# A change to a kernel

A Trainium2 kernel in raw Bass for eight cores. Each change is traced through the code before it is run; then its result is given, and at the end why.

## The inputs

From the reference program:

~~~python
kernel_name = 'mk_adj_resnorm_d1_adj_r2_12a254'
_drawn_inputs = setup_inputs
def setup_inputs(seed: int=0):
    np.random.seed(seed)
    _w = jnp.asarray
    def _rec_inputs():
        import jax
        import jax.numpy as jnp
        _gk = jax.random.key(seed)
        x = 7.22e-05 + 1 * jax.random.normal(jax.random.fold_in(_gk, 1), (4096, 512), jnp.float32)
        _a = jax.random.bernoulli(jax.random.fold_in(_gk, 2), 0.00195312, (4096, 4096))
        _a = jnp.logical_or(_a, jnp.swapaxes(_a, -1, -2))
        _a = jnp.logical_or(_a, jnp.eye(4096, dtype=bool))
        _af = _a.astype(jnp.float32)
        adj = _af
        return (x, adj)
    x, adj = _rec_inputs()
    def _L0_gnn_setup():
        import jax, jax.numpy as jnp
        import numpy as np
        N = 4096
        D = 512
        key = jax.random.key(seed)
        ks = jax.random.split(key, 13)
        w_scale = 1.0 / np.sqrt(D)
        inp = {'query': jax.random.normal(ks[0], (N, D), dtype=jnp.float32), 'key': jax.random.normal(ks[1], (N, D), dtype=jnp.float32), 'value': jax.random.normal(ks[2], (N, D), dtype=jnp.float32), 'adj_matrix': jax.random.randint(ks[3], (N, N), 0, 2).astype(jnp.float32), 'Wq': jax.random.normal(ks[4], (D, D), dtype=jnp.float32) * w_scale, 'bq': jax.random.normal(ks[5], (D,), dtype=jnp.float32) * 0.01, 'Wk': jax.random.normal(ks[6], (D, D), dtype=jnp.float32) * w_scale, 'bk': jax.random.normal(ks[7], (D,), dtype=jnp.float32) * 0.01, 'Wv': jax.random.normal(ks[8], (D, D), dtype=jnp.float32) * w_scale, 'bv': jax.random.normal(ks[9], (D,), dtype=jnp.float32) * 0.01, 'Wm': jax.random.normal(ks[10], (D, D), dtype=jnp.float32) * w_scale, 'bm': jax.random.normal(ks[11], (D,), dtype=jnp.float32) * 0.01}
        return inp
    _L0_gnn_all = _L0_gnn_setup()
    _L0_gnn_in = {k: v for k, v in _L0_gnn_all.items() if k in ('key', 'value', 'Wq', 'bq', 'Wk', 'bk', 'Wv', 'bv', 'Wm', 'bm')}
    del _L0_gnn_all
    return {'x': x, 'adj': adj, 'L0_gnn_key': _L0_gnn_in['key'], 'L0_gnn_value': _L0_gnn_in['value'], 'L0_gnn_Wq': _L0_gnn_in['Wq'], 'L0_gnn_bq': _L0_gnn_in['bq'], 'L0_gnn_Wk': _L0_gnn_in['Wk'], 'L0_gnn_bk': _L0_gnn_in['bk'], 'L0_gnn_Wv': _L0_gnn_in['Wv'], 'L0_gnn_bv': _L0_gnn_in['bv'], 'L0_gnn_Wm': _L0_gnn_in['Wm'], 'L0_gnn_bm': _L0_gnn_in['bm']}
def setup_inputs(seed=0):
    import zlib
    import numpy as np
    out = dict(_drawn_inputs(seed))
    spreads = {}
    factors = {'L0_gnn_bq': 64.0, 'L0_gnn_bk': 64.0, 'L0_gnn_bv': 6.107, 'L0_gnn_bm': 5.687}
    for name, (base, spread) in spreads.items():
        noise = np.random.default_rng([zlib.crc32(name.encode()), seed]).standard_normal(out[name].shape)
        drawn = base * np.exp(spread * noise) if base else spread * noise
        out[name] = jnp.asarray(drawn.astype(out[name].dtype))
    for name, factor in factors.items():
        out[name] = (out[name] * factor).astype(out[name].dtype)
    return out
~~~

## The kernel

This version passes the check below.

~~~python
from contextlib import ExitStack
import concourse.bass as bass
from concourse import mybir
ALU = mybir.AluOpType
ACT = mybir.ActivationFunctionType
AX = mybir.AxisListType
F32 = mybir.dt.float32
F32R = mybir.dt.float32r
ADD_PARTITIONS = bass.bass_isa.ReduceOp.add
CORES = 8
P = 128
N = 4096
D = 512
ROWS = N // CORES
G = ROWS // P
C = D // P
W = 512
PIECES = W // P
NB = N // W
KT = N // P
PAIR = 2
PAIRS = KT // PAIR
BLOCK_PAIRS = PIECES // PAIR
SCORE_UNITS = [(PAIR * u, PAIR) for u in range(PAIRS - 1)] + [(KT - 2, 1), (KT - 1, 1)]
VALUE_UNITS = [(0, 1), (1, 1)] + [(PAIR * u, PAIR) for u in range(1, PAIRS)]
VALUE_FIRST = {first: w for w, (first, _) in enumerate(VALUE_UNITS)}
MASK = 1e9
SCALE = 1.0 / float(N) ** 0.5 / MASK
CUT = 1e-5 / MASK
EPS = 1e-5
SLOTS = 3
WM = 2
WV = NB + 1
V0 = WV + 1
ITEMS = V0 + NB
START = 3
ADJ_SLOTS = 2
BANKS = 8
P_RING = 4
MAGS = 2
WARM_FLAT, WARM_UP = 2, 10
TURN_AT, SPREAD_AT = (2, 1), (2, 3)
TURN_BANK, TOP_BANK = 0, 1
WVM_BANKS = (4, 5, 6, 7)
O_BANKS = (0, 2, 3, 4)
WHOLE, HALVES = slice(0, D), (slice(0, D // 2), slice(D // 2, D))
OUT_PARTS = [(0, WHOLE, 7), (1, WHOLE, 1), (2, WHOLE, 6), (3, HALVES[0], 5), (3, HALVES[1], 0)]
STATS, EPS_TUPLE = 6, 3
STAT_WIDTH = 2 * STATS + EPS_TUPLE
EPS_AT = (STATS, STATS, STATS, 2 * STATS)
WVM_SPLITS = {3: 1, 12: 2, 13: 3}
BM_UNIT, X_UNIT = 3, 8
def gnn_attention(nc, xw, x, adj, Wk, Wv, WmT, keyT, value, biases, bm, ident_in, out):
    x_t = x.rearrange("(g p) d -> p g d", p=P)
    out_t = out.rearrange("(g p) d -> p g d", p=P)
    wv_t, wm_t = (w.rearrange("(c p) d -> p c d", p=P) for w in (Wv, WmT))
    value_t = value.rearrange("(b k p) d -> b p k d", k=PIECES, p=P)
    with ExitStack() as ctx:
        def sb(name, shape, dt=F32, where=ctx):
            return where.enter_context(nc.sbuf_tensor(name, [P] + shape, dt))
        def sem(name):
            return ctx.enter_context(nc.semaphore(name))
        bank = ctx.enter_context(nc.psum_tensor("bank", [P, BANKS, W], F32))
        ident = sb("ident", [P])
        ratio, noise = sb("ratio", [P]), sb("noise", [P])
        bias_c = sb("bias_c", [3, C])
        bk_scaled, bq_bk = sb("bk_scaled", [C]), sb("bq_bk", [C])
        bq_bk_sum = sb("bq_bk_sum", [1])
        min_col = sb("min_col", [G])
        rinv = sb("rinv", [G])
        stats, mean_var = sb("stats", [G, STAT_WIDTH]), sb("mean_var", [G, 2])
        minus_half, rs, shift = (sb(n, [G]) for n in ("minus_half", "rs", "shift"))
        raw = [sb(f"raw{k}", [PIECES, W]) for k in range(SLOTS)]
        hi = [sb(f"hi{k}", [PIECES, W], F32R) for k in range(SLOTS)]
        lo = [sb(f"lo{k}", [PIECES, W], F32R) for k in range(SLOTS)]
        mag = sb("mag", [MAGS, PAIR, ROWS])
        with ExitStack() as score_phase:
            qp_h, qp_l = (sb(n, [C, ROWS], F32R, score_phase) for n in ("qp_h", "qp_l"))
            adj_s = sb("adj_s", [ADJ_SLOTS, PIECES, ROWS], F32, score_phase)
            minima = sb("minima", [PAIR, ROWS], F32, score_phase)
            r_rows = sb("r_rows", [ROWS], F32, score_phase)
        o_h, o_l = sb("o_h", [C, ROWS], F32R), sb("o_l", [C, ROWS], F32R)
        wvm_h, wvm_l = sb("wvm_h", [C, D], F32R), sb("wvm_l", [C, D], F32R)
        sums = sb("sums", [PAIR, ROWS])
        bm_row = sb("bm_row", [D])
        with ExitStack() as early:
            wk_s = sb("wk_s", [C, D], F32, early)
            wk_h, wk_l = (sb(n, [C, D], F32R, early) for n in ("wk_h", "wk_l"))
            xw_s = sb("xw_s", [C, ROWS + D], F32, early)
            xt_s, wq_s = xw_s[:, :, 0:ROWS], xw_s[:, :, ROWS:]
            wq_h, wq_l = (sb(n, [C, D], F32R, early) for n in ("wq_h", "wq_l"))
            xt_h, xt_l = (sb(n, [C, ROWS], F32R, early) for n in ("xt_h", "xt_l"))
            q_h, q_l = (sb(n, [C, ROWS], F32R, early) for n in ("q_h", "q_l"))
            q_bk = sb("q_bk", [C, ROWS], F32, early)
        p_h, p_l = sb("p_h", [P_RING, ROWS], F32R), sb("p_l", [P_RING, ROWS], F32R)
        with ExitStack() as before_y:
            wm_h = sb("wm_h", [C, D], F32R, before_y)
        y = sb("y", [G, D])
        wm_l = sb("wm_l", [C, D], F32R)
        vb, vb_rows = sb("vb", [D]), sb("vb_rows", [D])
        row_sum = sums[:, 1]
        t_s = sb("t_s", [KT, ROWS])
        xt0_in, wq0_in = sem("xt0_in"), sem("wq0_in")
        xw_in = [sem(f"xw_in{c}") for c in range(1, C)]
        wk_in = [sem(f"wk_in{c}") for c in range(C)]
        bias_in, bm_in, ident_in_sem, x_in = sem("bias_in"), sem("bm_in"), sem("ident_in"), sem("x_in")
        block_in = [sem(f"block_in{k}") for k in range(SLOTS)]
        adj_in = [sem(f"adj_in{k}") for k in range(ADJ_SLOTS)]
        out_stored, last_stored = sem("out_stored"), sem("last_stored")
        xt_hi, xt_lo = sem("xt_hi"), sem("xt_lo")
        wq_hi, wq_lo = sem("wq_hi"), sem("wq_lo")
        wk_hi, wk_lo = sem("wk_hi"), sem("wk_lo")
        piece_hi, piece_lo = sem("piece_hi"), sem("piece_lo")
        noise_set = sem("noise_set")
        q_done, q_hi, q_lo = sem("q_done"), sem("q_hi"), sem("q_lo")
        qp_done, qp_hi, qp_lo = sem("qp_done"), sem("qp_hi"), sem("qp_lo")
        bias_op, q_bk_done = sem("bias_op"), sem("q_bk_done")
        r_done, seeded = sem("r_done"), sem("seeded")
        scored, weighted = sem("scored"), sem("weighted")
        mag_done, masked = sem("mag_done"), sem("masked")
        min_part, min_turned, min_done = sem("min_part"), sem("min_turned"), sem("min_done")
        min_spread = sem("min_spread")
        wvm_done, wvm_hi, wvm_lo = sem("wvm_done"), sem("wvm_hi"), sem("wvm_lo")
        vb_part = sem("vb_part")
        vb_spread, xb_done = sem("vb_spread"), sem("xb_done")
        shifted, exp_done = sem("shifted"), sem("exp_done")
        ph_done, pl_done, pv_done = sem("ph_done"), sem("pl_done"), sem("pv_done")
        summed, row_sums, rinv_done = sem("summed"), sem("row_sums"), sem("rinv_done")
        own_sums = sem("own_sums")
        o_done, o_hi, o_lo = sem("o_done"), sem("o_hi"), sem("o_lo")
        projected, y_done, stats_done = sem("projected"), sem("y_done"), sem("stats_done")
        var_ready, half_set, eps_set = sem("var_ready"), sem("half_set"), sem("eps_set")
        root_done, shift_ready = sem("root_done"), sem("shift_ready")
        scaled, normed = sem("scaled"), sem("normed")
        block = ctx.enter_context(nc.Block())
        def ring(item):
            return item if item < WM else item - 1
        def parts(item):
            return (wm_h, wm_l) if item == WM else (hi[ring(item) % SLOTS], lo[ring(item) % SLOTS])
        def key_item(b):
            return b if b < WM else b + 1
        def consumed(place):
            if place < NB:
                return scored, PIECES * (place + 1)
            if place == NB:
                return wvm_done, C
            return pv_done, PIECES * (place - NB)
        @block.sync
        def _(sp):
            def load_block(item):
                if item >= SLOTS:
                    sp.wait_ge(piece_lo, BLOCK_PAIRS * (item - SLOTS + 1))
                if item == WM + SLOTS:
                    sp.wait_ge(vb_part, C)
                src = (wm_t if item == WM else keyT[ring(item)] if item < WV else wv_t if item == WV
                       else value_t[item - V0])
                sp.dma_start(raw[item % SLOTS][:], src).then_inc(block_in[item % SLOTS], 16)
            def load_adj(b):
                if b >= ADJ_SLOTS:
                    sp.wait_ge(weighted, BLOCK_PAIRS * (b - ADJ_SLOTS + 1))
                sp.dma_start(adj_s[:, b % ADJ_SLOTS], adj[b]).then_inc(adj_in[b % ADJ_SLOTS], 16)
            sp.dma_start(xt_s[:, 0], xw[0][:, 0:ROWS]).then_inc(xt0_in, 16)
            sp.dma_start(wq_s[:, 0], xw[0][:, ROWS:]).then_inc(wq0_in, 16)
            for c in range(1, C):
                sp.dma_start(xw_s[:, c], xw[c]).then_inc(xw_in[c - 1], 16)
            sp.dma_start(bias_c[:], biases).then_inc(bias_in, 16)
            for c in range(C):
                sp.dma_start(wk_s[:, c], Wk[c * P:(c + 1) * P]).then_inc(wk_in[c], 16)
            for item in range(START):
                load_block(item)
            load_adj(0)
            sp.dma_start(ident[:], ident_in).then_inc(ident_in_sem, 16)
            load_adj(1)
            for item in range(START, 2 * START):
                load_block(item)
            for b in range(NB):
                if b + ADJ_SLOTS < NB:
                    load_adj(b + ADJ_SLOTS)
                load_block(b + 2 * START)
            sp.wait_ge(seeded, PAIRS)
            sp.dma_start(bm_row[0:1], bm).then_inc(bm_in, 16)
            sp.wait_ge(wvm_done, C)
            sp.dma_start(y[:], x_t).then_inc(x_in, 16)
            for item in range(NB + 2 * START, ITEMS):
                load_block(item)
            for g in range(G - 1):
                sp.wait_ge(normed, g + 1)
                sp.dma_start(out_t[:, g], y[:, g]).then_inc(out_stored, 16)
            sp.wait_ge(scaled, 1)
            sp.dma_start(out_t[:, G - 1, HALVES[0]], y[:, G - 1, HALVES[0]]).then_inc(out_stored, 16)
            sp.wait_ge(out_stored, 16 * G)
            sp.wait_ge(last_stored, 16)
        @block.tensor
        def _(pe):
            def times(dst, a, b, start, stop):
                (ah, al), (bh, bl) = a, b
                pe.matmul(dst, ah, bh, start=start, stop=False, skip_group_check=True)
                pe.matmul(dst, ah, bl, start=False, stop=False, skip_group_check=True)
                return pe.matmul(dst, al, bh, start=False, stop=stop, skip_group_check=True)
            def cols(k):
                return slice(k * P, (k + 1) * P)
            ones = nc.const_aps.tensor(1.0, [P, P], F32)
            for _ in range(WARM_FLAT):
                pe.matmul(bank[:, 0, 0:P], ones, ones, start=True, stop=True)
            pe.wait_ge(noise_set, 2)
            for _ in range(WARM_UP):
                pe.matmul(bank[:, 0, 0:P], noise[:], noise[:], start=True, stop=True)
            for c in range(C):
                if c < C - 1:
                    pe.wait_ge(xt_hi, c + 1)
                    for o in range(C):
                        pe.wait_ge(wq_hi, c + 1)
                        pe.matmul(bank[:, 4 + o], wq_h[:, c, cols(o)], xt_h[:, c], start=c == 0, stop=False,
                                  skip_group_check=True)
                    pe.wait_ge(xt_lo, c + 1)
                    for o in range(C):
                        pe.matmul(bank[:, 4 + o], wq_h[:, c, cols(o)], xt_l[:, c], start=False, stop=False,
                                  skip_group_check=True)
                    pe.wait_ge(wq_lo, c + 1)
                    for o in range(C):
                        pe.matmul(bank[:, 4 + o], wq_l[:, c, cols(o)], xt_h[:, c], start=False, stop=False,
                                  skip_group_check=True)
                else:
                    pe.wait_ge(xt_lo, c + 1)
                    pe.wait_ge(wq_lo, c + 1)
                    for o in range(C):
                        times(bank[:, 4 + o], (wq_h[:, c, cols(o)], wq_l[:, c, cols(o)]), (xt_h[:, c], xt_l[:, c]),
                              False, True).then_inc(q_done, 1)
            for o in range(C):
                pe.wait_ge(wk_lo, o + 1)
                pe.wait_ge(q_lo, o + 1)
                for d in range(C):
                    mm = times(bank[:, d], (wk_h[:, o, cols(d)], wk_l[:, o, cols(d)]),
                               (q_h[:, o], q_l[:, o]), o == 0, o == C - 1)
                    if o == C - 1:
                        mm.then_inc(qp_done, 1)
            for kt in range(KT):
                b, piece = divmod(kt, PIECES)
                k_h, k_l = parts(key_item(b))
                if kt % PAIR == 0:
                    pe.wait_ge(seeded, kt // PAIR + 1)
                if kt % PIECES == 0:
                    pe.wait_ge(piece_lo, BLOCK_PAIRS * (key_item(b) + 1))
                for c in range(C):
                    if kt == 0:
                        pe.wait_ge(qp_lo, c + 1)
                    mm = times(bank[:, (kt + 4) % BANKS], (k_h[:, c, cols(piece)], k_l[:, c, cols(piece)]),
                               (qp_h[:, c], qp_l[:, c]), False, c == C - 1)
                mm.then_inc(scored, 1)
            pe.wait_ge(ident_in_sem, 16)
            wv_h, wv_l = parts(WV)
            for i in range(C):
                pe.wait_ge(weighted, PAIRS - 4 + i // PAIR + 1)
                for c in range(C):
                    if i == 0 and c % PAIR == 0:
                        pe.wait_ge(piece_lo, BLOCK_PAIRS * WV + c // PAIR + 1)
                    if (i, c) == TURN_AT:
                        pe.wait_ge(min_part, len(SCORE_UNITS))
                        for g in range(G):
                            mm = pe.transpose(bank[:, TURN_BANK, cols(g)], minima[:, 0, cols(g)], ident[:])
                        mm.then_inc(min_turned, 1)
                    if (i, c) == SPREAD_AT:
                        pe.wait_ge(min_done, 1)
                        for g in range(G):
                            mm = pe.transpose(bank[:, TOP_BANK, cols(g)], min_col[:, g:g + 1].broadcast_to([P, P]),
                                              ident[:])
                        mm.then_inc(min_spread, 1)
                    mm = times(bank[:, WVM_BANKS[i]], (wv_h[:, c, cols(i)], wv_l[:, c, cols(i)]),
                               (wm_h[:, c], wm_l[:, c]), c == 0, c == C - 1)
                mm.then_inc(wvm_done, 1)
            for kt in range(KT):
                j, piece = divmod(kt, PIECES)
                v_h, v_l = parts(V0 + j)
                if kt in VALUE_FIRST:
                    pe.wait_ge(pl_done, VALUE_FIRST[kt] + 1)
                if piece % PAIR == 0:
                    pe.wait_ge(piece_lo, BLOCK_PAIRS * (V0 + j) + piece // PAIR + 1)
                for d in range(C):
                    if kt == 0 and d == C - 1:
                        pe.wait_ge(wvm_lo, 1)
                    mm = times(bank[:, O_BANKS[d]], (v_h[:, piece, cols(d)], v_l[:, piece, cols(d)]),
                               (p_h[:, kt % P_RING], p_l[:, kt % P_RING]), kt == 0, kt == KT - 1)
                    if kt == KT - 1:
                        mm.then_inc(o_done, 1)
                if kt < KT - 1:
                    mm.then_inc(pv_done, 1)
            pe.wait_ge(wvm_lo, C)
            for k, (g, out_cols, to) in enumerate(OUT_PARTS):
                for d in range(C):
                    if k == 0:
                        pe.wait_ge(o_lo, d + 1)
                    mm = times(bank[:, to, out_cols], (o_h[:, d, cols(g)], o_l[:, d, cols(g)]),
                               (wvm_h[:, d, out_cols], wvm_l[:, d, out_cols]), d == 0, d == C - 1)
                mm.then_inc(projected, 1)
        @block.scalar
        def _(act):
            def split_pieces(item, h):
                k = item % SLOTS
                if h == 0:
                    act.wait_ge(block_in[k], 16 * (item // SLOTS + 1))
                    if item > SLOTS:
                        act.wait_ge(*consumed(ring(item) - SLOTS))
                two = slice(PAIR * h, PAIR * (h + 1))
                act.activation(parts(item)[0][:, two], raw[k][:, two], ACT.Copy).then_inc(piece_hi, 1)
            def seed(u):
                if u == 0:
                    act.wait_ge(r_done, 1)
                    act.wait_ge(q_lo, C)
                    act.wait_ge(q_bk_done, C)
                elif u == 2:
                    act.wait_ge(qp_lo, C)
                elif u >= 4:
                    act.wait_ge(weighted, u - 4 + 1)
                first = (PAIR * u + 4) % BANKS
                act.activation(bank[:, first:first + PAIR], r_rows[:].unsqueeze(1).broadcast_to([P, PAIR, ROWS]),
                               ACT.Copy).then_inc(seeded, 1)
            act.wait_ge(xt0_in, 16)
            act.activation(xt_h[:, 0], xt_s[:, 0], ACT.Copy).then_inc(xt_hi, 1)
            for c in range(1, C):
                act.wait_ge(xw_in[c - 1], 16)
                act.activation(xt_h[:, c], xt_s[:, c], ACT.Copy).then_inc(xt_hi, 1)
            def round_wk(o):
                act.wait_ge(wk_in[o], 16)
                act.activation(wk_h[:, o], wk_s[:, o], ACT.Copy).then_inc(wk_hi, 1)
            def round_q(o):
                act.wait_ge(q_done, o + 1)
                act.activation(q_h[:, o], bank[:, 4 + o], ACT.Identity, bias=bias_c[:, 0, o:o + 1]).then_inc(q_hi, 1)
            round_wk(0)
            round_wk(1)
            act.wait_ge(bias_in, 16)
            for o in range(C):
                round_q(o)
            round_wk(2)
            round_wk(3)
            for item in range(WM):
                for h in range(BLOCK_PAIRS):
                    split_pieces(item, h)
            seed(0)
            for d in range(C):
                act.wait_ge(qp_done, d + 1)
                act.activation(qp_h[:, d], bank[:, d], ACT.Copy, scale=SCALE).then_inc(qp_hi, 1)
            seed(1)
            seed(2)
            seed(3)
            for h in range(BLOCK_PAIRS):
                split_pieces(WM, h)
            for i, (kt, count) in enumerate(SCORE_UNITS):
                if i < PAIRS:
                    split_pieces(START + i // BLOCK_PAIRS, i % BLOCK_PAIRS)
                act.wait_ge(weighted, i + 1)
                if i >= MAGS:
                    act.wait_ge(masked, i - MAGS + 1)
                act.activation(mag[:, i % MAGS, 0:count], t_s[:, kt:kt + count], ACT.Abs).then_inc(mag_done, 1)
                if i + 4 < PAIRS:
                    seed(i + 4)
            def exp(w):
                kt, count = VALUE_UNITS[w]
                act.wait_ge(shifted, w + 1)
                act.activation(t_s[:, kt:kt + count], t_s[:, kt:kt + count], ACT.Exp,
                               scale=-MASK).then_inc(exp_done, 1)
            def split_p(w):
                kt, count = VALUE_UNITS[w]
                act.wait_ge(exp_done, w + 1)
                if kt >= P_RING:
                    act.wait_ge(pv_done, kt + count - P_RING)
                ring = slice(kt % P_RING, kt % P_RING + count)
                act.activation(p_h[:, ring], t_s[:, kt:kt + count], ACT.Copy).then_inc(ph_done, 1)
            def split_wvm(i):
                act.wait_ge(wvm_done, i + 1)
                act.activation(wvm_h[:, i], bank[:, WVM_BANKS[i]], ACT.Copy).then_inc(wvm_hi, 1)
            split_wvm(0)
            exp(0)
            split_p(0)
            exp(1)
            split_p(1)
            exp(2)
            for w in range(1, len(VALUE_UNITS)):
                if w > 1:
                    split_p(w)
                if 1 < w < len(VALUE_UNITS) - 1:
                    exp(w + 1)
                if V0 + 1 + (w - 1) // BLOCK_PAIRS < ITEMS:
                    split_pieces(V0 + 1 + (w - 1) // BLOCK_PAIRS, (w - 1) % BLOCK_PAIRS)
                if w in WVM_SPLITS:
                    split_wvm(WVM_SPLITS[w])
            for d in range(C):
                act.wait_ge(o_done, d + 1)
                act.activation(o_h[:, d], bank[:, O_BANKS[d]], ACT.Copy).then_inc(o_hi, 1)
            for g in range(G - 1):
                act.wait_ge(shift_ready, g + 1)
                act.activation(y[:, g], y[:, g], ACT.Identity, bias=shift[:, g:g + 1],
                               scale=rs[:, g:g + 1]).then_inc(normed, 1)
            act.wait_ge(scaled, 2)
            act.dma_start(out_t[:, G - 1, HALVES[1]], y[:, G - 1, HALVES[1]]).then_inc(last_stored, 16)
            act.wait_ge(last_stored, 16)
        @block.gpsimd
        def _(pool):
            pool.wait_ge(wq_lo, C - 1)
            pool.memset(minus_half[:], -0.5).then_inc(half_set, 1)
            pool.wait_ge(q_bk_done, C)
            pool.partition_all_reduce(r_rows[:], q_bk[:, C - 1], P, ADD_PARTITIONS).then_inc(r_done, 1)
            pool.wait_ge(vb_part, C + 1)
            pool.partition_all_reduce(vb_rows[:], vb[:], P, ADD_PARTITIONS).then_inc(vb_spread, 1)
            pool.wait_ge(summed, len(VALUE_UNITS) - 1)
            pool.partition_all_reduce(row_sum, sums[:, 0], P, ADD_PARTITIONS).then_inc(row_sums, 1)
            pool.wait_ge(half_set, 1)
            for g in range(G):
                one = slice(g, g + 1)
                pool.wait_ge(var_ready, g + 1)
                pool.tensor_tensor(rs[:, one], mean_var[:, g, 1:2], minus_half[:, one], ALU.pow).then_inc(root_done, 1)
                if g < G - 1:
                    pool.wait_ge(root_done, g + 1)
                    pool.tensor_scalar(shift[:, one], mean_var[:, g, 0:1], rs[:, one], -1.0, ALU.mult,
                                       ALU.mult).then_inc(shift_ready, 1)
        @block.vector
        def _(dve):
            dve.memset(ratio[:], -0.97).then_inc(noise_set, 1)
            dve.wait_ge(noise_set, 1)
            dve.tensor_tensor_scan(noise[:], ratio[:], ratio[:], 0.37, ALU.mult, ALU.add).then_inc(noise_set, 1)
            def minus_hi(lo_part, whole, hi_part):
                return dve.tensor_tensor(lo_part, whole, hi_part.bitcast(F32), ALU.subtract)
            def split_pieces(item, h):
                k = item % SLOTS
                two = slice(PAIR * h, PAIR * (h + 1))
                dve.wait_ge(piece_hi, BLOCK_PAIRS * item + h + 1)
                hi_part, lo_part = parts(item)
                minus_hi(lo_part[:, two], raw[k][:, two], hi_part[:, two]).then_inc(piece_lo, 1)
            for c in range(C):
                dve.wait_ge(*((wq0_in, 16) if c == 0 else (xw_in[c - 1], 16)))
                dve.tensor_copy(wq_h[:, c], wq_s[:, c]).then_inc(wq_hi, 1)
                dve.wait_ge(xt_hi, c + 1)
                minus_hi(xt_l[:, c], xt_s[:, c], xt_h[:, c]).then_inc(xt_lo, 1)
                dve.wait_ge(wq_hi, c + 1)
                minus_hi(wq_l[:, c], wq_s[:, c], wq_h[:, c]).then_inc(wq_lo, 1)
            dve.wait_ge(bias_in, 16)
            dve.tensor_scalar(bk_scaled[:], bias_c[:, 1], SCALE, None, ALU.mult).then_inc(bias_op, 1)
            dve.wait_ge(bias_op, 1)
            dve.tensor_tensor(bq_bk[:], bias_c[:, 0], bk_scaled[:], ALU.mult).then_inc(bias_op, 1)
            dve.wait_ge(bias_op, 2)
            dve.tensor_reduce(bq_bk_sum[:], bq_bk[:], AX.X, ALU.add).then_inc(bias_op, 1)
            def lower_wk(o):
                dve.wait_ge(wk_hi, o + 1)
                minus_hi(wk_l[:, o], wk_s[:, o], wk_h[:, o]).then_inc(wk_lo, 1)
            def lower_q(o):
                dve.wait_ge(q_hi, o + 1)
                dve.scalar_tensor_tensor(q_l[:, o], bank[:, 4 + o], bias_c[:, 0, o:o + 1], q_h[:, o].bitcast(F32),
                                         ALU.add, ALU.subtract).then_inc(q_lo, 1)
            def add_to_bias_row(o):
                if o == 0:
                    dve.wait_ge(bias_op, 3)
                    dve.tensor_scalar(q_bk[:, 0], bank[:, 4], bk_scaled[:, 0:1], bq_bk_sum[:, 0:1], ALU.mult,
                                      ALU.add).then_inc(q_bk_done, 1)
                else:
                    dve.wait_ge(q_hi, o + 1)
                    dve.wait_ge(q_bk_done, o)
                    dve.scalar_tensor_tensor(q_bk[:, o], bank[:, 4 + o], bk_scaled[:, o:o + 1], q_bk[:, o - 1],
                                             ALU.mult, ALU.add).then_inc(q_bk_done, 1)
            lower_wk(0)
            lower_wk(1)
            lower_q(0)
            lower_q(1)
            for o in range(C):
                add_to_bias_row(o)
            lower_wk(2)
            lower_q(2)
            lower_wk(3)
            lower_q(3)
            split_pieces(0, 0)
            split_pieces(0, 1)
            for d in range(C):
                dve.wait_ge(qp_hi, d + 1)
                dve.scalar_tensor_tensor(qp_l[:, d], bank[:, d], SCALE, qp_h[:, d].bitcast(F32), ALU.mult,
                                         ALU.subtract).then_inc(qp_lo, 1)
            split_pieces(1, 0)
            split_pieces(1, 1)
            def weigh(i):
                kt, count = SCORE_UNITS[i]
                b, piece = divmod(kt, PIECES)
                dve.wait_ge(scored, kt + count)
                if piece == 0:
                    dve.wait_ge(adj_in[b % ADJ_SLOTS], 16 * (b // ADJ_SLOTS + 1))
                first = (kt + 4) % BANKS
                dve.tensor_tensor(t_s[:, kt:kt + count], bank[:, first:first + count],
                                  adj_s[:, b % ADJ_SLOTS, piece:piece + count], ALU.mult).then_inc(weighted, 1)
            def mask(i):
                kt, count = SCORE_UNITS[i]
                dve.wait_ge(mag_done, i + 1)
                dve.scalar_tensor_tensor(t_s[:, kt:kt + count], mag[:, i % MAGS, 0:count], CUT, t_s[:, kt:kt + count],
                                         ALU.is_lt, ALU.subtract).then_inc(masked, 1)
            def minimum(i):
                kt, count = SCORE_UNITS[i]
                half = slice(0, PAIR) if count == PAIR else slice(kt % PAIR, kt % PAIR + 1)
                dve.wait_ge(masked, i + 1)
                if i > 1:
                    dve.wait_ge(min_part, min(i, PAIRS - 1) - 1)
                so_far = t_s[:, 0:PAIR] if i == 1 else minima[:, half]
                dve.tensor_tensor(minima[:, half], so_far, t_s[:, kt:kt + count], ALU.min).then_inc(min_part, 1)
            def add_bias_part(c):
                src = raw[WM % SLOTS][:, c]
                if c == 0:
                    dve.tensor_scalar(vb[:], src, bias_c[:, 2, 0:1], None, ALU.mult).then_inc(vb_part, 1)
                else:
                    dve.wait_ge(vb_part, c)
                    dve.scalar_tensor_tensor(vb[:], src, bias_c[:, 2, c:c + 1], vb[:], ALU.mult,
                                             ALU.add).then_inc(vb_part, 1)
            def split_wvm(i):
                dve.wait_ge(wvm_hi, i + 1)
                minus_hi(wvm_l[:, i], bank[:, WVM_BANKS[i]], wvm_h[:, i]).then_inc(wvm_lo, 1)
            for h in range(BLOCK_PAIRS):
                split_pieces(WM, h)
            add_bias_part(0)
            LAST = len(SCORE_UNITS) - 1
            for i in range(PAIRS - 1):
                weigh(i)
                if 0 < i < C:
                    add_bias_part(i)
                split_pieces(START + i // BLOCK_PAIRS, i % BLOCK_PAIRS)
                if i > 1:
                    minimum(i - 1)
                if i < PAIRS - 2:
                    mask(i)
            weigh(LAST - 1)
            mask(LAST - 2)
            weigh(LAST)
            mask(LAST - 1)
            minimum(LAST - 2)
            minimum(LAST - 1)
            mask(LAST)
            minimum(LAST)
            dve.wait_ge(min_part, LAST)
            dve.tensor_tensor(minima[:, 0], minima[:, 0], minima[:, 1], ALU.min).then_inc(min_part, 1)
            split_wvm(0)
            dve.wait_ge(min_turned, 1)
            dve.tensor_reduce(min_col[:], bank[:, TURN_BANK].rearrange("p (g k) -> p g k", k=P), AX.X,
                              ALU.min).then_inc(min_done, 1)
            def lower(w):
                kt, count = VALUE_UNITS[w]
                if w == 0:
                    dve.wait_ge(min_spread, 1)
                top = bank[:, TOP_BANK].unsqueeze(1).broadcast_to([P, count, ROWS])
                dve.tensor_tensor(t_s[:, kt:kt + count], t_s[:, kt:kt + count], top, ALU.subtract).then_inc(shifted, 1)
            def split_p(w):
                kt, count = VALUE_UNITS[w]
                ring = slice(kt % P_RING, kt % P_RING + count)
                dve.wait_ge(ph_done, w + 1)
                minus_hi(p_l[:, ring], t_s[:, kt:kt + count], p_h[:, ring]).then_inc(pl_done, 1)
            def add_up(w):
                kt, count = VALUE_UNITS[w]
                if w == 2:
                    dve.wait_ge(exp_done, w + 1)
                    dve.tensor_tensor(sums[:], t_s[:, 0:PAIR], t_s[:, kt:kt + count], ALU.add).then_inc(summed, 1)
                elif w > 2:
                    dve.wait_ge(exp_done, w + 1)
                    dve.wait_ge(summed, w - 2)
                    dve.tensor_tensor(sums[:], sums[:], t_s[:, kt:kt + count], ALU.add).then_inc(summed, 1)
            split_pieces(V0, 1)
            lower(0)
            lower(1)
            lower(2)
            split_p(0)
            split_p(1)
            lower(3)
            for w in range(1, len(VALUE_UNITS)):
                if w > 1:
                    split_p(w)
                    if w + 2 < len(VALUE_UNITS):
                        lower(w + 2)
                    add_up(w)
                if V0 + 1 + (w - 1) // BLOCK_PAIRS < ITEMS:
                    split_pieces(V0 + 1 + (w - 1) // BLOCK_PAIRS, (w - 1) % BLOCK_PAIRS)
                if w in WVM_SPLITS:
                    split_wvm(WVM_SPLITS[w])
                if w == BM_UNIT:
                    dve.wait_ge(bm_in, 16)
                    dve.wait_ge(vb_part, C)
                    dve.tensor_tensor(vb[0:1], vb[0:1], bm_row[0:1], ALU.add).then_inc(vb_part, 1)
                if X_UNIT <= w < X_UNIT + G:
                    g = w - X_UNIT
                    if g == 0:
                        dve.wait_ge(vb_spread, 1)
                        dve.wait_ge(x_in, 16)
                    dve.tensor_tensor(y[:, g], vb_rows[:], y[:, g], ALU.add).then_inc(xb_done, 1)
            dve.memset(stats[:], 0.0).then_inc(eps_set, 1)
            dve.wait_ge(eps_set, 1)
            for g in range(G):
                dve.memset(stats[:, g, EPS_AT[g] + EPS_TUPLE - 1:EPS_AT[g] + EPS_TUPLE], EPS * D).then_inc(eps_set, 1)
            dve.wait_ge(summed, len(VALUE_UNITS) - 2)
            dve.tensor_tensor(sums[:, 0], sums[:, 0], sums[:, 1], ALU.add).then_inc(summed, 1)
            dve.wait_ge(row_sums, 1)
            row_sum_g = row_sum.rearrange("p (g k) -> p g k", k=P)
            dve.tensor_tensor(row_sum_g, row_sum_g, ident[:].unsqueeze(1).broadcast_to([P, G, P]),
                              ALU.mult).then_inc(own_sums, 1)
            dve.wait_ge(own_sums, 1)
            dve.tensor_reduce(rinv[:], row_sum_g, AX.X, ALU.add).then_inc(own_sums, 1)
            dve.wait_ge(own_sums, 2)
            dve.reciprocal(rinv[:], rinv[:]).then_inc(rinv_done, 1)
            for d in range(C):
                dve.wait_ge(o_hi, d + 1)
                minus_hi(o_l[:, d], bank[:, O_BANKS[d]], o_h[:, d]).then_inc(o_lo, 1)
            def residual(k):
                g, c, src = OUT_PARTS[k]
                dve.wait_ge(projected, k + 1)
                dve.scalar_tensor_tensor(y[:, g, c], bank[:, src, c], rinv[:, g:g + 1], y[:, g, c], ALU.mult,
                                         ALU.add).then_inc(y_done, 1)
            def statistics(k):
                g, c, _ = OUT_PARTS[k]
                first = (k - g) * STATS
                dve.wait_ge(y_done, k + 1)
                dve.bn_stats(stats[:, g, first:first + STATS], y[:, g, c]).then_inc(stats_done, 1)
            def moments(g, parts_done):
                dve.wait_ge(stats_done, parts_done)
                dve.bn_aggr(mean_var[:, g], stats[:, g, 0:EPS_AT[g] + EPS_TUPLE]).then_inc(var_ready, 1)
            dve.wait_ge(rinv_done, 1)
            dve.wait_ge(xb_done, G)
            dve.wait_ge(eps_set, 1 + G)
            for g in range(G - 1):
                residual(g)
                statistics(g)
                moments(g, g + 1)
            residual(G - 1)
            statistics(G - 1)
            residual(G)
            statistics(G)
            moments(G - 1, G + 1)
            dve.wait_ge(root_done, G)
            for half in HALVES:
                dve.tensor_scalar(y[:, G - 1, half], y[:, G - 1, half], mean_var[:, G - 1, 0:1], rs[:, G - 1:G],
                                  ALU.subtract, ALU.mult).then_inc(scaled, 1)
def kernel(x, adj, L0_gnn_key, L0_gnn_value, L0_gnn_Wq, L0_gnn_bq, L0_gnn_Wk, L0_gnn_bk,
           L0_gnn_Wv, L0_gnn_bv, L0_gnn_Wm, L0_gnn_bm):
    import concourse.bacc as bacc
    import numpy as np
    from concourse.bass_utils import run_bass_kernel_spmd
    def turned(a):
        a = np.asarray(a).reshape(-1, W, C, P)
        return np.ascontiguousarray(a.transpose(0, 3, 2, 1))
    x, adj = np.asarray(x), np.asarray(adj)
    xT = turned(x).transpose(0, 2, 1, 3)
    WqT = np.asarray(L0_gnn_Wq).T.reshape(C, P, D)
    shared = {
        "Wk": np.ascontiguousarray(L0_gnn_Wk),
        "Wv": np.ascontiguousarray(L0_gnn_Wv), "WmT": np.ascontiguousarray(np.asarray(L0_gnn_Wm).T),
        "keyT": turned(L0_gnn_key), "value": np.ascontiguousarray(L0_gnn_value),
        "biases": np.ascontiguousarray(np.stack([np.asarray(v).reshape(C, P) for v in
                                                 (L0_gnn_bq, L0_gnn_bk, L0_gnn_bv)]).transpose(2, 0, 1)),
        "bm": np.ascontiguousarray(np.asarray(L0_gnn_bm).reshape(1, D)),
        "ident": np.eye(P, dtype=np.float32),
    }
    in_maps = []
    for core in range(CORES):
        rows = slice(core * ROWS, (core + 1) * ROWS)
        own = {
            "xw": np.ascontiguousarray(np.concatenate([xT[core], WqT], axis=2)), "x": np.ascontiguousarray(x[rows]),
            "adj": np.ascontiguousarray(adj[rows].reshape(ROWS, NB, PIECES, P).transpose(1, 3, 2, 0)),
        }
        in_maps.append({f"{n}_in": a for n, a in {**own, **shared}.items()})
    nc = bacc.Bacc("TRN2", target_bir_lowering=False, num_devices=CORES, dynamic_dma_scratch_size=1024)
    args = {n: nc.dram_tensor(f"{n}_in", a.shape, F32, kind="ExternalInput").ap() for n, a in {**own, **shared}.items()}
    out = nc.dram_tensor("out_rows", (ROWS, D), F32, kind="ExternalOutput").ap()
    gnn_attention(nc, args["xw"], args["x"], args["adj"], args["Wk"], args["Wv"], args["WmT"],
                  args["keyT"], args["value"], args["biases"], args["bm"], args["ident"], out)
    results = run_bass_kernel_spmd(nc, in_maps, core_ids=list(range(CORES))).results
    return np.concatenate([r["out_rows"] for r in results])
~~~

## The check

Each version is built for the chip and then run in the instruction-level simulator with its race detector on. The run must end, and the outputs must be finite and agree with the reference within bounds. A version can fail by a data race, a semaphore race, a deadlock, NaN or inf, wrong values, a read of memory that it has not written, or a refusal by the build. The simulator fills memory that was never written with NaN and refuses most reads of bytes that still belong to an earlier tile. The race detector takes semaphore waits and drains, with what follows from them, as order. Queue order serves between TensorE's matmuls and transposes, except in the row-tile case below; on another engine it does not order a compute instruction's write after an earlier compute instruction's read, whatever the distance. It also counts as data races, when nothing orders them, two engines on one PSUM bank and 32-partition quadrant, reads included; two matmuls from different row tiles of one tiling mode into one bank and quadrant; and two Pool instructions in which different Q7 cores both read or both write the same 16 partitions, the cores being counted from each operand's start partition. A wait on an engine's compute instruction covers its earlier compute instructions. Most reads of SBUF or PSUM bytes last written under another tensor's name are refused, padding included.

## Change 1, to the kernel above

~~~diff
--- before.py
+++ after.py
@@ -7,6 +7,7 @@
 F32 = mybir.dt.float32
 F32R = mybir.dt.float32r
 ADD_PARTITIONS = bass.bass_isa.ReduceOp.add
+MAX_PARTITIONS = bass.bass_isa.ReduceOp.max
 CORES = 8
 P = 128
 N = 4096
@@ -39,16 +40,14 @@
 P_RING = 4
 MAGS = 2
 WARM_FLAT, WARM_UP = 2, 10
-TURN_AT, SPREAD_AT = (2, 1), (2, 3)
-TURN_BANK, TOP_BANK = 0, 1
 WVM_BANKS = (4, 5, 6, 7)
-O_BANKS = (0, 2, 3, 4)
+O_BANKS = (0, 1, 2, 3)
 WHOLE, HALVES = slice(0, D), (slice(0, D // 2), slice(D // 2, D))
-OUT_PARTS = [(0, WHOLE, 7), (1, WHOLE, 1), (2, WHOLE, 6), (3, HALVES[0], 5), (3, HALVES[1], 0)]
+OUT_PARTS = [(0, WHOLE, 7), (1, WHOLE, 4), (2, WHOLE, 6), (3, HALVES[0], 5), (3, HALVES[1], 0)]
 STATS, EPS_TUPLE = 6, 3
 STAT_WIDTH = 2 * STATS + EPS_TUPLE
 EPS_AT = (STATS, STATS, STATS, 2 * STATS)
-WVM_SPLITS = {3: 1, 12: 2, 13: 3}
+WVM_SPLITS = {3: 0, 5: 1, 12: 2, 13: 3}
 BM_UNIT, X_UNIT = 3, 8
 def gnn_attention(nc, xw, x, adj, Wk, Wv, WmT, keyT, value, biases, bm, ident_in, out):
     x_t = x.rearrange("(g p) d -> p g d", p=P)
@@ -66,7 +65,6 @@
         bias_c = sb("bias_c", [3, C])
         bk_scaled, bq_bk = sb("bk_scaled", [C]), sb("bq_bk", [C])
         bq_bk_sum = sb("bq_bk_sum", [1])
-        min_col = sb("min_col", [G])
         rinv = sb("rinv", [G])
         stats, mean_var = sb("stats", [G, STAT_WIDTH]), sb("mean_var", [G, 2])
         minus_half, rs, shift = (sb(n, [G]) for n in ("minus_half", "rs", "shift"))
@@ -74,10 +72,11 @@
         hi = [sb(f"hi{k}", [PIECES, W], F32R) for k in range(SLOTS)]
         lo = [sb(f"lo{k}", [PIECES, W], F32R) for k in range(SLOTS)]
         mag = sb("mag", [MAGS, PAIR, ROWS])
+        top_rows = mag[:, 0, 0]
         with ExitStack() as score_phase:
             qp_h, qp_l = (sb(n, [C, ROWS], F32R, score_phase) for n in ("qp_h", "qp_l"))
             adj_s = sb("adj_s", [ADJ_SLOTS, PIECES, ROWS], F32, score_phase)
-            minima = sb("minima", [PAIR, ROWS], F32, score_phase)
+            maxima = sb("maxima", [PAIR, ROWS], F32, score_phase)
             r_rows = sb("r_rows", [ROWS], F32, score_phase)
         o_h, o_l = sb("o_h", [C, ROWS], F32R), sb("o_l", [C, ROWS], F32R)
         wvm_h, wvm_l = sb("wvm_h", [C, D], F32R), sb("wvm_l", [C, D], F32R)
@@ -118,8 +117,7 @@
         r_done, seeded = sem("r_done"), sem("seeded")
         scored, weighted = sem("scored"), sem("weighted")
         mag_done, masked = sem("mag_done"), sem("masked")
-        min_part, min_turned, min_done = sem("min_part"), sem("min_turned"), sem("min_done")
-        min_spread = sem("min_spread")
+        max_part, top_done = sem("max_part"), sem("top_done")
         wvm_done, wvm_hi, wvm_lo = sem("wvm_done"), sem("wvm_hi"), sem("wvm_lo")
         vb_part = sem("vb_part")
         vb_spread, xb_done = sem("vb_spread"), sem("xb_done")
@@ -239,47 +237,46 @@
                 k_h, k_l = parts(key_item(b))
                 if kt % PAIR == 0:
                     pe.wait_ge(seeded, kt // PAIR + 1)
-                if kt % PIECES == 0:
-                    pe.wait_ge(piece_lo, BLOCK_PAIRS * (key_item(b) + 1))
+                    pe.wait_ge(piece_lo, BLOCK_PAIRS * key_item(b) + piece // PAIR + 1)
                 for c in range(C):
                     if kt == 0:
                         pe.wait_ge(qp_lo, c + 1)
                     mm = times(bank[:, (kt + 4) % BANKS], (k_h[:, c, cols(piece)], k_l[:, c, cols(piece)]),
                                (qp_h[:, c], qp_l[:, c]), False, c == C - 1)
                 mm.then_inc(scored, 1)
-            pe.wait_ge(ident_in_sem, 16)
             wv_h, wv_l = parts(WV)
             for i in range(C):
                 pe.wait_ge(weighted, PAIRS - 4 + i // PAIR + 1)
                 for c in range(C):
                     if i == 0 and c % PAIR == 0:
                         pe.wait_ge(piece_lo, BLOCK_PAIRS * WV + c // PAIR + 1)
-                    if (i, c) == TURN_AT:
-                        pe.wait_ge(min_part, len(SCORE_UNITS))
-                        for g in range(G):
-                            mm = pe.transpose(bank[:, TURN_BANK, cols(g)], minima[:, 0, cols(g)], ident[:])
-                        mm.then_inc(min_turned, 1)
-                    if (i, c) == SPREAD_AT:
-                        pe.wait_ge(min_done, 1)
-                        for g in range(G):
-                            mm = pe.transpose(bank[:, TOP_BANK, cols(g)], min_col[:, g:g + 1].broadcast_to([P, P]),
-                                              ident[:])
-                        mm.then_inc(min_spread, 1)
                     mm = times(bank[:, WVM_BANKS[i]], (wv_h[:, c, cols(i)], wv_l[:, c, cols(i)]),
                                (wm_h[:, c], wm_l[:, c]), c == 0, c == C - 1)
                 mm.then_inc(wvm_done, 1)
             for kt in range(KT):
                 j, piece = divmod(kt, PIECES)
                 v_h, v_l = parts(V0 + j)
-                if kt in VALUE_FIRST:
+                if kt > 0 and kt in VALUE_FIRST:
                     pe.wait_ge(pl_done, VALUE_FIRST[kt] + 1)
                 if piece % PAIR == 0:
                     pe.wait_ge(piece_lo, BLOCK_PAIRS * (V0 + j) + piece // PAIR + 1)
+                if kt == 0:
+                    pe.wait_ge(ph_done, 1)
+                    for d in range(C):
+                        pe.matmul(bank[:, O_BANKS[d]], v_h[:, 0, cols(d)], p_h[:, 0], start=True, stop=False,
+                                  skip_group_check=True)
+                    for d in range(C):
+                        pe.matmul(bank[:, O_BANKS[d]], v_l[:, 0, cols(d)], p_h[:, 0], start=False, stop=False,
+                                  skip_group_check=True)
+                    pe.wait_ge(pl_done, 1)
+                    for d in range(C):
+                        mm = pe.matmul(bank[:, O_BANKS[d]], v_h[:, 0, cols(d)], p_l[:, 0], start=False, stop=False,
+                                       skip_group_check=True)
+                    mm.then_inc(pv_done, 1)
+                    continue
                 for d in range(C):
-                    if kt == 0 and d == C - 1:
-                        pe.wait_ge(wvm_lo, 1)
                     mm = times(bank[:, O_BANKS[d]], (v_h[:, piece, cols(d)], v_l[:, piece, cols(d)]),
-                               (p_h[:, kt % P_RING], p_l[:, kt % P_RING]), kt == 0, kt == KT - 1)
+                               (p_h[:, kt % P_RING], p_l[:, kt % P_RING]), False, kt == KT - 1)
                     if kt == KT - 1:
                         mm.then_inc(o_done, 1)
                 if kt < KT - 1:
@@ -357,7 +354,7 @@
                 kt, count = VALUE_UNITS[w]
                 act.wait_ge(shifted, w + 1)
                 act.activation(t_s[:, kt:kt + count], t_s[:, kt:kt + count], ACT.Exp,
-                               scale=-MASK).then_inc(exp_done, 1)
+                               scale=MASK).then_inc(exp_done, 1)
             def split_p(w):
                 kt, count = VALUE_UNITS[w]
                 act.wait_ge(exp_done, w + 1)
@@ -368,7 +365,6 @@
             def split_wvm(i):
                 act.wait_ge(wvm_done, i + 1)
                 act.activation(wvm_h[:, i], bank[:, WVM_BANKS[i]], ACT.Copy).then_inc(wvm_hi, 1)
-            split_wvm(0)
             exp(0)
             split_p(0)
             exp(1)
@@ -395,10 +391,12 @@
             act.wait_ge(last_stored, 16)
         @block.gpsimd
         def _(pool):
-            pool.wait_ge(wq_lo, C - 1)
+            pool.wait_ge(xt_lo, 1)
             pool.memset(minus_half[:], -0.5).then_inc(half_set, 1)
             pool.wait_ge(q_bk_done, C)
             pool.partition_all_reduce(r_rows[:], q_bk[:, C - 1], P, ADD_PARTITIONS).then_inc(r_done, 1)
+            pool.wait_ge(max_part, len(SCORE_UNITS))
+            pool.partition_all_reduce(top_rows, maxima[:, 0], P, MAX_PARTITIONS).then_inc(top_done, 1)
             pool.wait_ge(vb_part, C + 1)
             pool.partition_all_reduce(vb_rows[:], vb[:], P, ADD_PARTITIONS).then_inc(vb_spread, 1)
             pool.wait_ge(summed, len(VALUE_UNITS) - 1)
@@ -466,11 +464,11 @@
             lower_wk(3)
             lower_q(3)
             split_pieces(0, 0)
-            split_pieces(0, 1)
             for d in range(C):
                 dve.wait_ge(qp_hi, d + 1)
                 dve.scalar_tensor_tensor(qp_l[:, d], bank[:, d], SCALE, qp_h[:, d].bitcast(F32), ALU.mult,
                                          ALU.subtract).then_inc(qp_lo, 1)
+            split_pieces(0, 1)
             split_pieces(1, 0)
             split_pieces(1, 1)
             def weigh(i):
@@ -486,15 +484,15 @@
                 kt, count = SCORE_UNITS[i]
                 dve.wait_ge(mag_done, i + 1)
                 dve.scalar_tensor_tensor(t_s[:, kt:kt + count], mag[:, i % MAGS, 0:count], CUT, t_s[:, kt:kt + count],
-                                         ALU.is_lt, ALU.subtract).then_inc(masked, 1)
-            def minimum(i):
+                                         ALU.is_lt, ALU.subtract, reverse1=True).then_inc(masked, 1)
+            def maximum(i):
                 kt, count = SCORE_UNITS[i]
                 half = slice(0, PAIR) if count == PAIR else slice(kt % PAIR, kt % PAIR + 1)
                 dve.wait_ge(masked, i + 1)
                 if i > 1:
-                    dve.wait_ge(min_part, min(i, PAIRS - 1) - 1)
-                so_far = t_s[:, 0:PAIR] if i == 1 else minima[:, half]
-                dve.tensor_tensor(minima[:, half], so_far, t_s[:, kt:kt + count], ALU.min).then_inc(min_part, 1)
+                    dve.wait_ge(max_part, min(i, PAIRS - 1) - 1)
+                so_far = t_s[:, 0:PAIR] if i == 1 else maxima[:, half]
+                dve.tensor_tensor(maxima[:, half], so_far, t_s[:, kt:kt + count], ALU.max).then_inc(max_part, 1)
             def add_bias_part(c):
                 src = raw[WM % SLOTS][:, c]
                 if c == 0:
@@ -514,30 +512,27 @@
                 weigh(i)
                 if 0 < i < C:
                     add_bias_part(i)
-                split_pieces(START + i // BLOCK_PAIRS, i % BLOCK_PAIRS)
+                if i < PAIRS - 2:
+                    split_pieces(START + i // BLOCK_PAIRS, i % BLOCK_PAIRS)
                 if i > 1:
-                    minimum(i - 1)
+                    maximum(i - 1)
                 if i < PAIRS - 2:
                     mask(i)
+            mask(LAST - 2)
             weigh(LAST - 1)
-            mask(LAST - 2)
+            maximum(LAST - 2)
             weigh(LAST)
             mask(LAST - 1)
-            minimum(LAST - 2)
-            minimum(LAST - 1)
+            maximum(LAST - 1)
             mask(LAST)
-            minimum(LAST)
-            dve.wait_ge(min_part, LAST)
-            dve.tensor_tensor(minima[:, 0], minima[:, 0], minima[:, 1], ALU.min).then_inc(min_part, 1)
-            split_wvm(0)
-            dve.wait_ge(min_turned, 1)
-            dve.tensor_reduce(min_col[:], bank[:, TURN_BANK].rearrange("p (g k) -> p g k", k=P), AX.X,
-                              ALU.min).then_inc(min_done, 1)
+            maximum(LAST)
+            dve.wait_ge(max_part, LAST)
+            dve.tensor_tensor(maxima[:, 0], maxima[:, 0], maxima[:, 1], ALU.max).then_inc(max_part, 1)
             def lower(w):
                 kt, count = VALUE_UNITS[w]
                 if w == 0:
-                    dve.wait_ge(min_spread, 1)
-                top = bank[:, TOP_BANK].unsqueeze(1).broadcast_to([P, count, ROWS])
+                    dve.wait_ge(top_done, 1)
+                top = top_rows.unsqueeze(1).broadcast_to([P, count, ROWS])
                 dve.tensor_tensor(t_s[:, kt:kt + count], t_s[:, kt:kt + count], top, ALU.subtract).then_inc(shifted, 1)
             def split_p(w):
                 kt, count = VALUE_UNITS[w]
@@ -553,6 +548,7 @@
                     dve.wait_ge(exp_done, w + 1)
                     dve.wait_ge(summed, w - 2)
                     dve.tensor_tensor(sums[:], sums[:], t_s[:, kt:kt + count], ALU.add).then_inc(summed, 1)
+            split_pieces(V0, 0)
             split_pieces(V0, 1)
             lower(0)
             lower(1)
@@ -587,6 +583,7 @@
             dve.wait_ge(summed, len(VALUE_UNITS) - 2)
             dve.tensor_tensor(sums[:, 0], sums[:, 0], sums[:, 1], ALU.add).then_inc(summed, 1)
             dve.wait_ge(row_sums, 1)
+            dve.wait_ge(ident_in_sem, 16)
             row_sum_g = row_sum.rearrange("p (g k) -> p g k", k=P)
             dve.tensor_tensor(row_sum_g, row_sum_g, ident[:].unsqueeze(1).broadcast_to([P, G, P]),
                               ALU.mult).then_inc(own_sums, 1)
~~~

### Trace

1. Hunks in order.
- `MAX_PARTITIONS` is added.
- `TURN_AT`, `SPREAD_AT`, `TURN_BANK` and `TOP_BANK` go. `O_BANKS` becomes (0,1,2,3), part 1 goes to bank 4, and `WVM_SPLITS` becomes {3:0, 5:1, 12:2, 13:3}.
- `min_col` goes, `top_rows = mag[:, 0, 0]` arrives, and `minima` becomes `maxima` at the same place and size.
- Semaphores `min_*` become `max_part` and `top_done`.
- PE scores: the `piece_lo` wait moves from once per block to once per pair of `kt`, with a smaller count.
- PE: the ident wait and both transpose groups go. Value tile 0 is unrolled term by term, and the `wvm_lo` 1 wait goes.
- ACT: `scale=MASK`; the early `split_wvm(0)` goes.
- Pool: the first wait becomes `xt_lo` 1; a max all-reduce into `top_rows` is added.
- DVE: `split_pieces(0, 1)` moves behind the `qp_l` loop. `mask` gains `reverse1=True`, and minimum becomes maximum. The tail is reordered, `split_pieces(V0, 0)` moves later, `lower` reads `top_rows`, and an ident wait is added.

2. Banks. Score tile `kt` uses bank (kt+4)%8, so tiles 28..31 sit in 0,1,2,3. Value tile 0 writes those banks after `pe.wait_ge(ph_done, 1)`. That follows `exp(0)`, which waits for `shifted` 1, and `lower(0)` comes on DVE after `weigh(16)`. The old bank readers are finished. wvm uses 4..7, and value work no longer touches bank 4, so the removed `wvm_lo` 1 wait protected nothing that remains. Output to 7,4,6,5 follows `pe.wait_ge(wvm_lo, C)`; output to 0 follows `o_lo` 4. Closed.

3. Value tile 0. `start=True` happens once in each of four distinct banks; the later terms use `start=False`, and tiles 1..31 pass `False`. The Trainium skill's page "PSUM — Partial Sum Buffer" says a `first_mm` clears its own bank only, so the groups do not disturb each other. `v_h`/`v_l` at `piece` 0 are indexed by piece in the first free dimension, and `piece_lo` 2·10+0+1 = 21 covers pieces 0 and 1. `p_l` is read after `pl_done` 1. `pv_done` gets its 1 from the last matmul, then `continue`. Closed.

4. wvm splits. Both engines walk indices 0,1,2,3 at w = 3,5,12,13, so `wvm_hi` and `wvm_lo` counts match their indices. PE finishes wvm before the value loop and needs only `weighted` 14 and `piece_lo` 20. `wvm_h` lies over `adj_s` (16 KiB of `qp` first, then 16 KiB of `adj_s`). ACT has waited for `weighted` 17 before that. Closed.

5. `top_rows`, a [P, ROWS] view. Pool writes it after `max_part` 17: maximum(1..16) gives 16 and the final combine gives 17. The last reader of mag slot 0 is `mask(16)`, earlier on DVE and covered by that wait; its ACT writer precedes it by `mag_done`. `lower(0)` waits for `top_done` 1. `sums` overlays `maxima`; its first write is `add_up(2)`, after `top_done`, so Pool's read has ended. The next Pool reduce waits for `vb_part` 5, incremented at w = 3, also after `top_done`. The previous reduce is ordered by `r_done`, `seeded`, `scored`, `weighted`. Closed.

6. Signs. `mask` used to give (mag<CUT) − t; reversed it gives t − (mag<CUT). Read as the operand swap its name states, maximum and `scale=MASK` give exp(MASK·(t − max)), the same exponent as before. Closed on values.

7. DVE counts. `piece_lo` order: items 0,1,2, then i = 0..13 gives items 3..9, then V0's h = 0 and 1. That makes 22 in item order. ACT's `piece_hi` covers the same items through i = 15. `mask(14)` before `weigh(15)` needs `mag_done` 15; ACT's unit 14 needs `weighted` 15 and `split_pieces(10, 0)`, whose wait is `scored` 28, which PE reaches. The new `maximum(14)` waits for `max_part` 13. No cycle.

8. The score wait. The line is now `pe.wait_ge(piece_lo, BLOCK_PAIRS * key_item(b) + piece // PAIR + 1)`. For kt = 0 that is 1, for kt = 2 it is 2; for kt = 4 (item 1) it is 3; for kt = 28 (b = 7, item 8) it is 17 and for kt = 30 it is 18. What does count 1 cover? `split_pieces(0, 0)` writes `lo_part[:, 0:2]`, that is, the first free index 0 and 1. How is the key read? By `k_h[:, c, cols(piece)]` with `c` running 0..3. `turned` gives [block, P, C, W], so the first free index of a key item is the contraction chunk `c`, not the piece. Every score tile needs all four chunks, so tile 0 also reads `lo0[:, 2]` and `lo0[:, 3]`, which `split_pieces(0, 1)` writes at count 2.

9. Does another wait cover it? Before kt = 0 PE waits for `seeded` 1. ACT reaches `seed(0)` after rounding items 0 and 1, so `hi0` is covered. `lo0` is DVE's. `qp_lo` c+1 goes up to 4, and those increments come from the `qp_l` loop, which now stands before `split_pieces(0, 1)`. In the old order `qp_lo` would have implied it; in the new order it does not. `seed(0)` waits for `q_lo` and `q_bk_done`, also earlier on DVE. Nothing orders the DVE write of `lo0[:, 2:4]` against PE's reads at kt = 0 and 1.

10. In time: at c = 2 PE needs `qp_lo` 3, and its third matmul reads `k_l[:, 2]` while DVE still has `qp_l(3)` and then a 1024-element subtract ahead. The read most likely comes first and meets bytes never written, which the simulator holds as NaN. The same access pair is an unordered read and write. Later blocks have the same gap: kt = 4 waits for 3 while chunks 2 and 3 of item 1 arrive at 4; kt = 28 waits for 17 while item 8 needs 18.

11. Remaining: `ident` is now read only by DVE after `ident_in_sem` 16; `minus_half` is a fresh tensor and `half_set` still guards it. Both close.

12. Weighing: the one fault is the halved `piece_lo` wait applied to chunk-indexed key data, made effective at kt = 0 by the moved split. It exists on every schedule, since no chain joins the two accesses. The primary description is a data race between PE's reads and DVE's write of `lo0[:, 2:4]`; the unwritten or NaN form is its possible appearance. The forecast is a failure by data race.

Verdict before the run: it fails with a data race (chance of passing: 3 in 100).

### Result

The version read memory that it had not written, or went out of bounds.

~~~text
RuntimeError: Attempt to read data for sbuf tensor lo0 (id: 25) accessed memory that's uninitialized
~~~

## Trying a fix

Steps 8 and 9 found it: `lo0` in the message is the `k_l` of key item 0, and chunks 2 and 3 arrive only at `piece_lo` 2, where tile 0 waits for 1. The wait belongs to chunk `c`, inside the loop, at each block's first tile; that keeps the moved `split_pieces(0, 1)`.

~~~diff
--- before.py
+++ after.py
@@ -238,6 +238,7 @@
                 if kt % PAIR == 0:
                     pe.wait_ge(seeded, kt // PAIR + 1)
-                    pe.wait_ge(piece_lo, BLOCK_PAIRS * key_item(b) + piece // PAIR + 1)
                 for c in range(C):
+                    if piece == 0 and c % PAIR == 0:
+                        pe.wait_ge(piece_lo, BLOCK_PAIRS * key_item(b) + c // PAIR + 1)
                     if kt == 0:
                         pe.wait_ge(qp_lo, c + 1)
~~~

The first tile of each block waits for the odd count before chunks 0 and 1 and for the even count before chunks 2 and 3; later tiles of the block inherit both. At kt = 0 the second wait is for 2, which DVE gives after a `qp_l` loop that needs no score, so no cycle arises. The last key item ends at 18, which DVE reaches at i = 11. The remaining risk is a second fault in the max reduce or the reordered tail; their counts close on recount. Chance of passing: 91 in 100.

The patched version passed the check.

The run confirms that the patched version passes the check; it was not run on a chip. The patch cures the fault and keeps `split_pieces(0, 1)` behind the `qp_l` loop. It gives up the wait by piece pairs: each block's first tile waits for both counts of its item, the second only before c = 2. Value tiles read by piece, so their `piece // PAIR` wait needs no such change.

## Why change 1 failed

A wait for a count covers what the producer wrote up to that count, and nothing that it writes later. `turned` yields [block, P, C, W], so each count of a key item fills two contraction chunks, and each score tile reads all four.

Before the change, PE waited for `BLOCK_PAIRS * (key_item(b) + 1)` once a block, which covers both halves. For item 0 the `qp_lo` waits also implied both, since `split_pieces(0, 1)` stood before that loop on DVE.

A chip would be harmed, by the code's missing order: PE could multiply stale bytes. This was not run on one.

The trace in hindsight. Steps 8 and 9 reached the cause. The error is in step 12, which called the "primary description" a data race and the unwritten read only "its possible appearance". Step 10 had already placed PE's read of `k_l[:, 2]` before `qp_l(3)` and the subtract of `split_pieces(0, 1)` as the likely order. It was the first use of `lo0[:, 2:4]`, as item 0 is the first user of slot 0. The check lists a read of memory not written as its own failure, and the run ended with that one.

Step 4 holds. By declaration order `o_h`, `o_l` come first, at 8 KiB each, over the 16 KiB of `qp_h`, `qp_l`, so `wvm_h`, `wvm_l` lie over the 16 KiB of `adj_s`, if addresses are reused in that order. The `weighted` wait covers it.

The trace named no second fault, and the patched version, which mends only the score wait, showed none.

To carry over. When a wait on a shared count is split into smaller counts, check which index of the buffer each count fills and which indices each consumer reads. If the uncovered read is the buffer's first use and comes before the write, forecast an unwritten read.
